# A change to a kernel

A Trainium2 kernel in raw Bass. Each change is traced through the code before it is run; then its result is given, and at the end why.

## The inputs

From the reference program:

~~~python
kernel_name = 'mk_adj_resnorm_d2_adj_r2_c49436'
_drawn_inputs = setup_inputs
def setup_inputs(seed: int=0):
    np.random.seed(seed)
    _w = jnp.asarray
    def _rec_inputs():
        import jax
        import jax.numpy as jnp
        _gk = jax.random.key(seed)
        x = -0.0005207 + 1.001 * jax.random.normal(jax.random.fold_in(_gk, 1), (4096, 128), jnp.float32)
        _w = (1.0 + jnp.arange(4096, dtype=jnp.float32)) ** (-0.5)
        _w = _w / _w.mean()
        _pij = jnp.clip(0.000488281 * _w[:, None] * _w[None, :], 0.0, 1.0)
        _a = jax.random.uniform(jax.random.fold_in(_gk, 2), (4096, 4096)) < _pij
        adj = _a.astype(jnp.int32)
        return (x, adj)
    x, adj = _rec_inputs()
    def _L0_gnn_setup():
        import jax, jax.numpy as jnp
        import numpy as np
        THETA = 0.5
        ALPHA = 0.2
        NEG_INF = -9000000000000000.0
        key = jax.random.key(seed)
        k1, k2, k3, k4, k5 = jax.random.split(key, 5)
        N, F_IN, F_OUT = (4096, 128, 128)
        h = jax.random.normal(k1, (N, F_IN), dtype=jnp.float32)
        adj = jax.random.randint(k2, (N, N), 0, 2, dtype=jnp.int32)
        cv_values = jax.random.uniform(k3, (N,), dtype=jnp.float32)
        g = 1.414
        bw = g * np.sqrt(6.0 / (F_IN + F_OUT))
        W = jax.random.uniform(k4, (F_IN, F_OUT), dtype=jnp.float32, minval=-bw, maxval=bw)
        ba = g * np.sqrt(6.0 / (2 * F_OUT + 1))
        a = jax.random.uniform(k5, (2 * F_OUT, 1), dtype=jnp.float32, minval=-ba, maxval=ba)
        return {'h': h, 'adj': adj, 'cv_values': cv_values, 'W': W, 'a': a}
    _L0_gnn_all = _L0_gnn_setup()
    _L0_gnn_in = {k: v for k, v in _L0_gnn_all.items() if k in ('cv_values', 'W', 'a')}
    del _L0_gnn_all
    def _L1_gnn_setup():
        import jax, jax.numpy as jnp
        import numpy as np
        N, D, H = (4096, 128, 128)
        KEEP_RATIO = 0.5
        TEMP = 1.0
        COS_EPS = 0.0001
        NEG = -9000000000000000.0
        def _cos_normalize(x):
            n = jnp.linalg.norm(x, axis=-1, keepdims=True)
            return x / jnp.maximum(n, COS_EPS)
        key = jax.random.key(seed)
        k1, k2, k3, k4 = jax.random.split(key, 4)
        features = jax.random.normal(k1, (N, D), dtype=jnp.float32)
        adj = jax.random.randint(k2, (N, N), 0, 2, dtype=jnp.int32)
        Wq = jax.random.normal(k3, (H, D), dtype=jnp.float32) * 0.001
        Wk = jax.random.normal(k4, (H, D), dtype=jnp.float32) * 0.001
        return {'features': features, 'adj': adj, 'Wq': Wq, 'Wk': Wk}
    _L1_gnn_all = _L1_gnn_setup()
    _L1_gnn_in = {k: v for k, v in _L1_gnn_all.items() if k in ('Wq', 'Wk')}
    del _L1_gnn_all
    return {'x': x, 'adj': adj, 'L0_gnn_cv_values': _L0_gnn_in['cv_values'], 'L0_gnn_W': _L0_gnn_in['W'], 'L0_gnn_a': _L0_gnn_in['a'], 'L1_gnn_Wq': _L1_gnn_in['Wq'], 'L1_gnn_Wk': _L1_gnn_in['Wk']}
def setup_inputs(seed=0):
    import zlib
    import numpy as np
    out = dict(_drawn_inputs(seed))
    spreads = {}
    factors = {}
    for name, (base, spread) in spreads.items():
        noise = np.random.default_rng([zlib.crc32(name.encode()), seed]).standard_normal(out[name].shape)
        drawn = base * np.exp(spread * noise) if base else spread * noise
        out[name] = jnp.asarray(drawn.astype(out[name].dtype))
    for name, factor in factors.items():
        out[name] = (out[name] * factor).astype(out[name].dtype)
    return out
~~~

## The kernel

This version passes the check below. Parts that the changes do not touch are left out, as marked.

~~~python
import concourse.bass as bass
from concourse import mybir
from contextlib import ExitStack
P = 128
ROWS = 512
SUBS = ROWS // P
CHUNK = 1024
THETA = 0.5
ALPHA = 0.2
NEG_INF = -9e15
EPS = 1e-5
COS_EPS = 1e-4
KEEP = 0.5
SPREAD = 60.0
EDGE = 255.0
QK_SCALE = 16.0
V_SCALE = 256.0
P_SHIFT = 5.0
LAG_0 = 3
LAG_1 = 3
NEWTON = 3
TINY = 1e-30
POW_GAP = 3
FINISH_GAP = 1
ROWS_AT = {0: (1, 1), 1: (1, 1), 2: (1, 1)}
FINISH_AT = {5: (2, 2), 10: (1, 1), 11: (1, 1), 12: (1, 1), 13: (1, 1)}
RSQRT_BITS = float(0x5F3759DF)
MASK_DOWN = 2.0 ** -20
MASK_STEP = 128.0
class Chain:
    def __init__(self, engine, sem, per):
        self.engine, self.sem, self.per, self.n, self.base = engine, sem, per, 0, 0
    def begin(self, turn):
        self.base, self.n = turn * self.per, 0
    def step(self, ins):
        ins.then_inc(self.sem, 1)
        self.n += 1
        assert self.n <= self.per
    def wait(self):
        self.engine.wait_ge(self.sem, self.base + self.n)
    def link(self, ins):
        self.step(ins)
        self.wait()
    def end(self):
        assert self.n == self.per, self.n
def build(nc, x, adj, cv, W, a, Wq, Wk, out, spread=SPREAD):
    fp32, fp16, i16, i32 = mybir.dt.float32, mybir.dt.float16, mybir.dt.int16, mybir.dt.int32
    u8 = mybir.dt.uint8
    ALU = mybir.AluOpType
    ACT = mybir.ActivationFunctionType
    AX = mybir.AxisListType.X
    N = x.shape[0]
    NT = N // P
    NB = N // ROWS
    QC = N // CHUNK
    UN = NT // 2
    UC = CHUNK // (2 * P)
    assert QC % 2 == 0 and NB % 2 == 0
    XG = NT // 4
    assert NB == 8
    def at(u):
        return u * UN // 16
    ctx = ExitStack()
    with ctx:
        def sb(name, shape, dt):
            return ctx.enter_context(nc.sbuf_tensor(name, shape, dt))
        def pb(name, shape, dt):
            return ctx.enter_context(nc.psum_tensor(name, shape, dt))
        def sem(name):
            return ctx.enter_context(nc.semaphore(name))
        XN = sb("x_rows", [P, NT, P], fp32)
        WH = sb("wh", [P, NT, P + 4], fp32)
        QK = sb("qk_t", [P, 4, N], fp16)
        VV = sb("v_parts", [P, 2, NT, P], fp16)
        RB = sb("r_rows", [P, N], fp32)
        STAGE = sb("stage", [P, 2, SUBS * CHUNK], i32)
        WORK = sb("work", [P, 6, 2 * ROWS], fp32)
        RN = sb("ratio_more", [P, 2, 2 * ROWS], fp32)
        MK = sb("edges_out", [P, QC, UC * 2 * ROWS], u8)
        OS = sb("out_t", [P, ROWS], fp32)
        ON = sb("out_rows", [P, SUBS, P + 2], fp32)
        H = sb("h", [P, SUBS, P], fp32)
        MN = sb("h_neg", [P, SUBS, P], fp32)
        EX = sb("h_exp", [P, SUBS, P], fp32)
        Y = sb("y", [P, SUBS, P], fp32)
        X1T = sb("x1_t", [P, ROWS], fp32)
        QKR = sb("qk_rows", [P, 2 * SUBS, P], fp32)
        SQ = sb("squares", [P, 2 * SUBS, P], fp32)
        DG = sb("diagonal", [P, P], fp32)
        NR = sb("norms", [P, 3, 2 * SUBS], fp32)
        ident = sb("ident", [P, P], fp32)
        ident16 = sb("ident16", [P, P], fp16)
        ones = sb("ones", [P, P], fp32)
        WX = sb("w_ext", [P, P + 2], fp32)
        WT = sb("w_t", [P, 3, P], fp32)
        WL = sb("w_raw", [P, 2, P], fp32)
        A2 = sb("a_cols", [P, 2], fp32)
        WA1 = sb("wa1_wide", [P, P], fp32)
        SX = sb("x_sums", [P, XG + 1], fp32)
        SXW = sb("x_sum_wide", [P, P], fp32)
        MWH = sb("mean_wh", [P, P], fp32)
        BD = sb("col_factors", [P, 2, NT], fp32)
        G = sb("g_rows", [P, 2, NT], fp32)
        ST = sb("stats", [P, 5], fp32)
        ST5 = sb("stats_row", [5, 1], fp32)
        SD = sb("stats_diag", [5, 5], fp32)
        SG = sb("stats_all", [P, 5], fp32)
        FL = sb("flag_parts", [P, 4], fp32)
        SH = sb("shifts", [P, 3], fp32)
        SC = sb("exp_scales", [P, 3], fp32)
        FLAG = sb("flag", [P, 1], i32)
        PB = sb("p_shift", [P, 1], fp32)
        HALF = sb("minus_half", [P, 2 * SUBS], fp32)
        J = sb("sums_matrix", [P, P + 1], fp32)
        S4 = sb("small", [P, 4, SUBS], fp32)
        MV = sb("mean_var", [P, 3, SUBS], fp32)
        BS = sb("bn", [P, SUBS, 6], fp32)
        RS = sb("rstd", [P, 3, SUBS], fp32)
        def nodes(rows):
            return rows.rearrange("(s p w) f -> p s (w f)", p=P, w=2)
        def twos(tiles):
            return tiles.rearrange("p (s w) f -> p s (w f)", w=2)
        XT = QK[:, 0:2, :].bitcast(fp32).rearrange("p a b -> p (a b)")
        T = pb("t_banks", [P, 2, 2, ROWS], fp32)
        X = pb("x_banks", [P, 4, ROWS], fp32)
        ADJ = STAGE[:, 1, :].bitcast(u8).rearrange("p (q c j) -> p q c j", q=QC, c=SUBS)
        WORDS = ADJ.bitcast(fp16)
        AT = T[:, :, :, :].bitcast(fp16).rearrange("p a b n -> p (a b) n")[:, :, 0:ROWS]
        ML = STAGE[:, 0, :].bitcast(u8).rearrange("p (q n) -> p q n", q=QC)
        EDGES = nc.dram_tensor("edges_t", (NB * QC, P, UC * 2 * ROWS), u8, kind="Internal").ap()
        R = [WORK[:, 0, :], WORK[:, 1, :], RN[:, 0, :], RN[:, 1, :]]
        WM = WORK[:, 2:6, :]
        def tiles(ap):
            return ap.rearrange("p (c f) -> p c f", f=P)
        E0 = X[:, 3, :]
        EL = X[:, 2:4, :].rearrange("p a (h n) -> p (a h) n", h=2)
        QB = X[:, 2:4, :]
        ACC = X[:, 0:2, :].rearrange("p a (h n) -> p (a h) n", h=2)
        V0 = WH[:, :, 2:P + 3]
        F1 = [X[:, 2, :], X[:, 3, :], T[:, 1, 0, :], T[:, 1, 1, :]] + [X[:, 2 + k % 2, :] for k in range(4)]
        x_in = [sem(f"x_in{k}") for k in range(4)]
        w_in, a_in, cv_in = sem("w_in"), sem("a_in"), sem("cv_in")
        adj_in = [sem(f"adj_in{q}") for q in range(QC)]
        consts, id0 = sem("consts"), sem("id0")
        wt_psum, wt_ready, wa_psum, wa_ready = sem("wt_psum"), sem("wt_ready"), sem("wa_psum"), sem("wa_ready")
        xt_psum, xt_ready, wh_psum, wh_ready = sem("xt_psum"), sem("xt_ready"), sem("wh_psum"), sem("wh_ready")
        stats_ready, stats_psum, stats_diag = sem("stats_ready"), sem("stats_psum"), sem("stats_diag")
        stats_all, shifts_ready = sem("stats_all"), sem("shifts_ready")
        bd_ready, v_scaled, g_ready = sem("bd_ready"), sem("v_scaled"), sem("g_ready")
        f1_psum, r_ready = sem("f1_psum"), sem("r_ready")
        sx_part, sx_chain, sx_ready, mean_psum = sem("sx_part"), sem("sx_chain"), sem("sx_ready"), sem("mean_psum")
        mask_go = sem("mask_go")
        t_ready, ratio_ready = sem("t_ready"), sem("ratio_ready")
        r_free = sem("r_free")
        mask_ready, mask_seen, pool_seen = sem("mask_ready"), sem("mask_seen"), sem("pool_seen")
        sp_seen = sem("sp_seen")
        mask_out = [sem(f"mask_out{q}") for q in range(QC)]
        mask_in = [sem(f"mask_in{q}") for q in range(QC)]
        w_ready, pv_done = sem("w_ready"), sem("pv_done")
        class Finish:
            def __init__(self, tag):
                self.os_ready = sem(f"os_ready{tag}")
                self.h_split = sem(f"h_split{tag}")
                self.ex_ready = sem(f"ex_ready{tag}")
                self.x1_ready = sem(f"x1_ready{tag}")
                self.x1t_psum = sem(f"x1t_psum{tag}")
                self.x1t_ready = sem(f"x1t_ready{tag}")
                self.qk_psum = sem(f"qk_psum{tag}")
                self.sq_ready = sem(f"sq_ready{tag}")
                self.var_ready = sem(f"var_ready{tag}")
                self.rstd_seed = sem(f"rstd_seed{tag}")
                self.norm_ready = sem(f"norm_ready{tag}")
                self.norm_seed = sem(f"norm_seed{tag}")
                self.inv_ready = sem(f"inv_ready{tag}")
                self.normed = sem(f"normed{tag}")
                self.qkt_psum = sem(f"qkt_psum{tag}")
                self.qkt_seen = sem(f"qkt_seen{tag}")
                self.qk_high = sem(f"qk_high{tag}")
                self.qk_done = sem(f"qk_done{tag}")
                self.chain = sem(f"finish_chain{tag}")
                self.qk_chain = sem(f"qk_chain{tag}")
        fin, gen = Finish(""), Finish("_wide")
        def steps(part, n):
            for _ in range(n):
                next(part, None)
        def whole(part):
            for _ in part:
                pass
        def fin_act_exp(act, f, e):
            act.wait_ge(f.h_split, e + 1)
            nc.scalar.activation(EX[:, :, :], MN[:, :, :], ACT.Exp).then_inc(f.ex_ready, 1)
        def fin_act_x1t(act, f, e):
            act.wait_ge(f.x1t_psum, e + 1)
            nc.scalar.copy(X1T[:, :], E0).then_inc(f.x1t_ready, 1)
            nc.scalar.copy(XN[:, bass.ds(e * SUBS, SUBS), :], Y[:, :, :])
            nc.scalar.activation(VV[:, 0, bass.ds(e * SUBS, SUBS), 0:P - 1], Y[:, :, 0:P - 1], ACT.Copy, scale=V_SCALE)
        def fin_act_squares(act, f, e):
            act.wait_ge(f.qk_psum, e + 1)
            nc.scalar.activation(SQ[:, :, :].rearrange("p c f -> p (c f)"), QB.rearrange("p a n -> p (a n)"),
                                 ACT.Square).then_inc(f.sq_ready, 1)
        def fin_act_scale(act, f, e):
            act.wait_ge(f.inv_ready, e + 1)
            rows = QB.rearrange("p a (h n) -> p (a h) n", n=P)
            for k in range(2 * SUBS):
                last = nc.scalar.activation(QKR[:, k, :], rows[:, k, :], ACT.Copy, scale=NR[:, 1, k:k + 1])
            last.then_inc(f.normed, 1)
        def fin_act_high(act, f, e):
            act.wait_ge(f.qkt_psum, e + 1)
            act.sem_inc(f.qkt_seen, 1)
            nc.scalar.activation(QK[:, 0:4:2, bass.ds(e * ROWS, ROWS)], QB, ACT.Copy, scale=QK_SCALE)\
                .then_inc(f.qk_high, 1)
        def fin_pool_rstd(pool, f, e):
            pool.wait_ge(f.var_ready, e + 1)
            pool.sem_inc(pool_seen, 1)
            pool.tensor_tensor(RS[:, 1, :], RS[:, 0, :], HALF[:, 0:SUBS], ALU.pow).then_inc(f.rstd_seed, 1)
        def fin_pool_norms(pool, f, e):
            pool.wait_ge(f.norm_ready, e + 1)
            pool.sem_inc(pool_seen, 1)
            pool.tensor_tensor(NR[:, 1, :], NR[:, 0, :], HALF[:, :], ALU.pow).then_inc(f.norm_seed, 1)
        def fin_pe_x1t(pe, f, e):
            pe.wait_ge(f.x1_ready, e + 1)
            for c in range(SUBS):
                last = nc.tensor.transpose(E0[:, c * P:(c + 1) * P], Y[:, c, :], ident[:, :])
            last.then_inc(f.x1t_psum, 1)
        def fin_pe_qk(pe, f, e):
            pe.wait_ge(f.x1t_ready, e + 1)
            for c in range(SUBS):
                last = nc.tensor.matmul(QB[:, c // 2, c % 2 * 2 * P:(c % 2 + 1) * 2 * P],
                                        X1T[:, c * P:(c + 1) * P], WT[:, 1:3, :].rearrange("p k n -> p (k n)"),
                                        start=True, stop=True)
            last.then_inc(f.qk_psum, 1)
        def fin_pe_qkt(pe, f, e):
            pe.wait_ge(f.normed, e + 1)
            for c in range(SUBS):
                for w in range(2):
                    last = nc.tensor.transpose(QB[:, w, c * P:(c + 1) * P], QKR[:, 2 * c + w, :], ident[:, :])
            last.then_inc(f.qkt_psum, 1)
# ... lines 238 to 252 left out
        RSQRT_STEPS = 2 + 3 * NEWTON
        def rsqrt(ch, v, y, t):
            ch.step(nc.vector.tensor_scalar(t.bitcast(i32), v.bitcast(i32), 1, None, ALU.logical_shift_right))
            yield
            ch.wait()
            ch.step(nc.vector.tensor_scalar(y.bitcast(i32), t.bitcast(i32), -1.0, RSQRT_BITS, ALU.mult, ALU.add))
            yield from newton(ch, v, y, t, NEWTON)
# ... lines 260 to 272 left out
        def seeded_rsqrt(dve, ch, v, y, t, ready, seed, e):
            nc.vector.nop().then_inc(ready, 1)
            for _ in range(POW_GAP):
                yield
            dve.wait_ge(seed, e + 1)
            yield from newton(ch, v, y, t, 1)
        NORM_STEPS = 6 + RSQRT_STEPS
        X1_STEPS = 6 + 3 + 2
        X1_STEPS_WIDE = 6 + RSQRT_STEPS + 2
        def norm(dve, ch, f, e):
            yield from norm_stats(ch)
            if f is fin:
                yield from seeded_rsqrt(dve, ch, RS[:, 0, :], RS[:, 1, :], RS[:, 2, :], f.var_ready, f.rstd_seed, e)
            else:
                yield from rsqrt(ch, RS[:, 0, :], RS[:, 1, :], RS[:, 2, :])
            yield from norm_rows(ch)
        def norm_stats(ch):
            for c in range(SUBS):
                last = nc.vector.bn_stats(BS[:, c, :], Y[:, c, :])
            ch.step(last)
            yield
            ch.wait()
            yield from norm_moments(ch)
# ... lines 296 to 312 left out
        def norm_rows(ch):
            for c in range(SUBS):
                last = nc.vector.tensor_scalar(Y[:, c, :], Y[:, c, :], MV[:, 0, c:c + 1], RS[:, 1, c:c + 1],
                                               ALU.subtract, ALU.mult)
            ch.step(last)
            yield
            ch.wait()
        QK_STEPS = 2 + 3
        QK_STEPS_WIDE = 2 + RSQRT_STEPS
        def fin_dve_normed(dve, f, e, ch):
            ch.begin(e)
            dve.wait_ge(f.sq_ready, e + 1)
            ch.step(nc.vector.tensor_reduce(NR[:, 0, :], SQ[:, :, :], AX, ALU.add))
            yield
# ... lines 327 to 340 left out
        def fin_dve_low(dve, f, e):
            dve.wait_ge(f.qk_high, e + 1)
            nc.vector.scalar_tensor_tensor(out=QK[:, 1:4:2, bass.ds(e * ROWS, ROWS)], in0=QB, scalar=QK_SCALE,
                                           in1=QK[:, 0:4:2, bass.ds(e * ROWS, ROWS)], op0=ALU.mult,
                                           op1=ALU.subtract).then_inc(f.qk_done, 1)
            yield
# ... lines 347 to 380 left out
        def load_edges(sp, b, q):
            sp.dma_start(ML[:, q, :], EDGES[bass.ds(b * QC + q, 1), :, :].rearrange("a p n -> p (a n)"))\
                .then_inc(mask_in[q], 16)
# ... lines 384 to 398 left out
        PH = WORK[:, 2:4, :].bitcast(fp16).rearrange("p a (s n) -> p (a s) n", s=2)
        PL = WORK[:, 4:6, :].bitcast(fp16).rearrange("p a (s n) -> p (a s) n", s=2)
        wide_in, rows_in, rows_free = sem("wide_in"), sem("rows_in"), sem("rows_free")
        f2_diag, f2_psum, f2_copied = sem("f2_diag"), sem("f2_psum"), sem("f2_copied")
# ... lines 403 to 407 left out
        AR = STAGE[:, 1, 0:N]
        PR = WORK[:, :, :].rearrange("p a b -> p (a b)")[:, 0:N]
        PT = RB
        SEQ = [(0, u) for u in range(12)] + [(1, u) for u in range(8)] \
            + [(0, u) for u in range(12, UN)] + [(1, u) for u in range(8, UN)]
        assert UN == 16
        def prime(slot):
            for h in range(2):
                last = nc.tensor.matmul(T[:, slot, h, :], ident16[:, :],
                                        VV[:, 0, 0:SUBS, :].rearrange("p c f -> p (c f)"), start=True, stop=False,
                                        skip_group_check=True)
            return last
        def seed(slot, q, i):
            return nc.scalar.activation(T[:, slot, :, :].rearrange("p h i -> p (h i)"),
                                        ML[:, q, i:i + 2 * ROWS], ACT.Copy, scale=MASK_STEP, bias=-EDGE * MASK_STEP)
        def first_seed(act, slot):
            act.wait_ge(primed, slot + 1)
            act.wait_ge(mask_in[0], 16)
            seed(slot, 0, slot * 2 * ROWS).then_inc(seeded, 1)
# ... lines 427 to 438 left out
            def keep_edges(b, q):
                sp.wait_ge(mask_ready, (b * QC + q + 1) * UC)
                sp.sem_inc(sp_seen, 1)
                sp.dma_start(EDGES[bass.ds(b * QC + q, 1), :, :].rearrange("a p n -> p (a n)"), MK[:, q, :])\
                    .then_inc(mask_out[q], 16)
# ... lines 444 to 469 left out
            def load(b, q):
                for c in range(0, SUBS, 2):
                    src = adj[bass.ds(b * ROWS + c * P, 2 * P), q * CHUNK:(q + 1) * CHUNK]
                    pool.dma_start(ADJ[:, q, c:c + 2, :], src.rearrange("(p w) j -> p w j", w=2))\
                        .then_inc(adj_in[q], 16)
# ... lines 475 to 516 left out
            def rows_factor(k, bank):
                act.wait_ge(f1_psum, k + 1)
                nc.scalar.activation(RB[:, k * ROWS:(k + 1) * ROWS], bank, ACT.Exp,
                                     bias=SH[:, 2:3], scale=SC[:, 1:2]).then_inc(r_ready, 1)
# ... lines 521 to 523 left out
            def ratio(b, u, first):
                if not (first and u < 4):
                    act.wait_ge(w_ready, b * UN + u - 3)
                    act.sem_inc(r_free, 1)
                for h in range(2):
                    jt = 2 * u + h
                    last = nc.scalar.activation(R[u % 4][:, h * ROWS:(h + 1) * ROWS],
                                                RB[:, bass.ds(b * ROWS, ROWS)], ACT.Copy,
                                                scale=BD[:, 1, jt:jt + 1])
                last.then_inc(ratio_ready, 1)
            def copy_out(e):
                act.wait_ge(pv_done, (e + 1) * UN)
                if not (isinstance(e, int) and e == 0):
                    act.wait_ge(fin.h_split, e)
                nc.scalar.copy(ON[:, :, 0:P + 1], ACC[:, :, 0:P + 1]).then_inc(fin.os_ready, 1)
# ... lines 539 to 577 left out
            def link(ins):
                own[0] += 1
                ins.then_inc(dve_chain, 1)
                dve.wait_ge(dve_chain, own[0])
# ... lines 582 to 622 left out
            def scale_rows(k):
                t = slice(k * NT // 4, (k + 1) * NT // 4)
                d = BD[:, 0, t].rearrange("p (t o) -> p t o", o=1).broadcast_to([P, NT // 4, P + 1])
                nc.vector.tensor_tensor(V0[:, t, :], V0[:, t, :], d, ALU.mult).then_inc(v_scaled, 1)
            def mean():
                dve.wait_ge(sx_part, XG)
                nc.vector.tensor_reduce(SX[:, XG:XG + 1], SX[:, 0:XG], AX, ALU.add).then_inc(sx_chain, 1)
                yield
                dve.wait_ge(sx_chain, 1)
                nc.vector.tensor_scalar(SXW[:, :], ones[:, :], SX[:, XG:XG + 1], None, ALU.mult).then_inc(sx_ready, 1)
                for _ in range(24):
                    yield
                dve.wait_ge(mean_psum, 1)
                nc.vector.tensor_scalar(MWH[:, :], X[:, 3, 0:P], 1.0 / N, None, ALU.mult).then_inc(sx_chain, 1)
                dve.wait_ge(sx_chain, 2)
                dve.wait_ge(g_ready, 1)
            def halves(ap):
                return ap.rearrange("p (h i) -> p h i", h=2)
# ... lines 641 to 661 left out
            def rows(e):
                yield from fin_dve_head(dve, e, hc)
                for _ in range(4):
                    yield
                yield from fin_dve_x1(dve, fin, e, xc)
# ... lines 667 to 697 left out
            def x_t(k):
                if k % 2 == 0:
                    pe.wait_ge(x_in[k // 2], 16)
                if k >= 2:
                    pe.wait_ge(xt_ready, k - 1)
                for c in range(4):
                    last = nc.tensor.transpose(X[:, k % 2, c * P:(c + 1) * P], XN[:, 4 * k + c, :], ident[:, :])
                last.then_inc(xt_psum, 1)
            def x_w(k):
                if k % 2 == 0:
                    pe.wait_ge(xt_ready, k // 2 + 1)
                if k >= 4:
                    pe.wait_ge(wh_ready, k - 3)
                for h in range(2):
                    last = nc.tensor.matmul(T[:, k // 2 % 2, k % 2, h * 256:h * 256 + P + 2],
                                            XT[:, (2 * k + h) * P:(2 * k + h + 1) * P], WX[:, 0:P + 2],
                                            start=True, stop=True)
                last.then_inc(wh_psum, 1)
            def spread_f1(k):
                nc.tensor.matmul(F1[k], WA1[:, :], XT[:, k * ROWS:(k + 1) * ROWS],
                                 start=True, stop=True).then_inc(f1_psum, 1)
# ... lines 719 to 739 left out
            def transposes(b, u, first):
                g = b * UN + u
                q = u // UC
                if u % UC == 0:
                    pe.wait_ge(adj_in[q], 32 * (b + 1))
                if not (first and u < 4):
                    pe.wait_ge(w_ready, g - 3)
                j = u % UC * P
                for c in range(SUBS):
                    last = nc.tensor.transpose(AT[:, u % 4, c * P:(c + 1) * P], WORDS[:, q, c, j:j + P], ident16[:, :])
                last.then_inc(t_ready, 1)
# ... lines 751 to 760 left out
                    for c in range(SUBS):
                        i = h * ROWS + c * P
                        last = nc.tensor.matmul(ACC[:, c, 0:P + 1], WM[:, u % 4, i:i + P], V0[:, jt, :],
                                                start=(jt == 0 and c % 2 == 0), stop=(jt == NT - 1),
                                                skip_group_check=True)
                last.then_inc(pv_done, 1)
            def first_pairs():
                transposes(0, 0, True)
                transposes(0, 1, True)
                for k in range(2):
                    pe.wait_ge(r_ready, k + 1)
                    spread_f1(4 + k)
                for k in range(2):
                    sums(0, k, True)
                    pe.wait_ge(r_ready, k + 3)
                    transposes(0, k + 2, True)
                transposes(0, 4, True)
            assert LAG_0 == 3
            def run_block(b, behind):
                if behind == 0:
                    first_pairs()
                for u in range(LAG_0 + 2 if behind == 0 else 0, UN):
                    if u != LAG_0 + 1:
                        transposes(b, u, behind == 0)
                    if u == LAG_0:
                        transposes(b, u + 1, behind == 0)
                    if behind == 0 and 5 <= u < 7:
                        pe.wait_ge(r_ready, u)
                        spread_f1(u + 1)
                    if u >= LAG_0:
                        sums(b, u - LAG_0, behind == 0)
                    elif behind > 0:
                        sums(b - 1, UN + u - LAG_0, behind == 1)
                    if u == at(9) and behind == 0:
                        pe.wait_ge(r_ready, NB)
                        pe.wait_ge(sx_ready, 1)
                        nc.tensor.matmul(X[:, 3, 0:P], SXW[:, :], WX[:, 2:P + 2], start=True, stop=True)\
                            .then_inc(mean_psum, 1)
                    if u == at(1) and behind > 1:
                        pe.wait_ge(fin.qk_done, b - 1)
                        fin_pe_x1t(pe, fin, b - 2)
                    if u == at(2) and behind > 1:
                        fin_pe_qk(pe, fin, b - 2)
                    if u == at(13) and behind > 1:
                        fin_pe_qkt(pe, fin, b - 2)
            run_block(0, 0)
            run_block(1, 1)
            with pe.Fori(2, NB) as b:
                run_block(b, 2)
            sums(NB - 1, UN - 3, False)
            pe.wait_ge(w_ready, NB * UN - 2)
            prime(0).then_inc(primed, 1)
            sums(NB - 1, UN - 2, False)
            pe.wait_ge(fin.qk_done, NB - 1)
            fin_pe_x1t(pe, fin, NB - 2)
            sums(NB - 1, UN - 1, False)
            prime(1).then_inc(primed, 1)
            fin_pe_qk(pe, fin, NB - 2)
            return flag[0]
        def columns(t):
            return slice(t // 2 * 2 * P + t % 2, (t // 2 + 1) * 2 * P, 2)
        def general_sp(sp):
            sp.wait_ge(pv_done, NB * UN)
            sp.wait_ge(fin.os_ready, NB)
            sp.wait_ge(mask_ready, NB * UN)
            sp.wait_ge(seeded, 2)
            sp.sem_inc(wide_seen, 1)
            with sp.Fori(0, NB) as e:
                for c in range(SUBS):
                    sp.wait_ge(rows_free, e * SUBS + c + 1)
                    src = adj[bass.ds(e * ROWS + c // 2 * 2 * P, 2 * P), :].rearrange("(p w) j -> p w j", w=2)
                    sp.dma_start(AR, src[:, c % 2, :]).then_inc(rows_in, 16)
            sp.wait_ge(wide_done, 2)
        def general_act(act):
            def rows(e):
                    for c in range(SUBS):
                        act.wait_ge(att_ready, e * SUBS + c + 1)
                        nc.scalar.activation(PR, PT[:, :], ACT.Exp, bias=S4[:, 0, 0:1],
                                             accum_out=S4[:, 1, 0:1]).then_inc(p_ready, 1)
                        for k in range(NT // 4):
                            act.wait_ge(pt_psum, (e * SUBS + c) * (NT // 4) + k + 1)
                            if k == 0:
                                act.wait_ge(p_ready, e * SUBS + c + 1)
                            nc.scalar.copy(PT[:, k * ROWS:(k + 1) * ROWS], T[:, k // 2 % 2, k % 2, :])\
                                .then_inc(pt_copied, 1)
            act.wait_ge(pv_done, NB * UN)
            act.wait_ge(fin.os_ready, NB)
            act.wait_ge(mask_ready, NB * UN)
            act.wait_ge(seeded, 2)
            act.sem_inc(wide_seen, 1)
            with act.Fori(0, NB - 2) as e:
                rows(e)
                fin_act_exp(act, gen, e)
                fin_act_x1t(act, gen, e)
                fin_act_squares(act, gen, e)
                fin_act_scale(act, gen, e)
                fin_act_high(act, gen, e)
            rows(NB - 2)
            fin_act_exp(act, gen, NB - 2)
            fin_act_x1t(act, gen, NB - 2)
            fin_act_squares(act, gen, NB - 2)
            rows(NB - 1)
            act.wait_ge(primed_again, 1)
            for slot in range(2):
                last = seed(slot, 0, slot * 2 * ROWS)
            last.then_inc(wide_done, 1)
            act.wait_ge(wide_done, 2)
        def general_dve(dve):
            wc, tc = Chain(dve, wide_chain, 1), Chain(dve, tile_chain, 8)
            xc = Chain(dve, gen.chain, X1_STEPS_WIDE)
            qc = Chain(dve, gen.qk_chain, QK_STEPS_WIDE)
            def rows(e):
                    for c in range(SUBS):
                        t = e * SUBS + c
                        tc.begin(t)
                        tc.step(nc.vector.tensor_scalar(S4[:, 2, 0:1], G[:, 0, bass.ds(t, 1)], THETA, None, ALU.mult))
                        tc.link(nc.vector.tensor_scalar(PR, F2B, WH[:, bass.ds(t, 1), 0:1]
                                                        .rearrange("p a b -> p (a b)"), None, ALU.add))
                        tc.link(nc.vector.scalar_tensor_tensor(out=PR, in0=PR, scalar=ALPHA, in1=PR,
                                                               op0=ALU.mult, op1=ALU.max))
                        tc.link(nc.vector.tensor_scalar(PR, PR, S4[:, 2, 0:1], None, ALU.add))
                        dve.wait_ge(rows_in, 16 * (t + 1))
                        nc.vector.tensor_scalar(PT[:, :], AR, -1.0, -NEG_INF, ALU.add, ALU.mult)
                        tc.link(nc.vector.tensor_tensor(PR, PR, AR, ALU.mult))
                        tc.link(nc.vector.tensor_tensor(PT[:, :], PT[:, :], PR, ALU.add))
                        tc.link(nc.vector.reduce_max(S4[:, 3, 0:1], PT[:, :], AX))
                        nc.vector.tensor_scalar(S4[:, 0, 0:1], S4[:, 3, 0:1], -1.0, None, ALU.mult)\
                            .then_inc(att_ready, 1)
                        dve.sem_inc(rows_free, 1)
                        dve.wait_ge(hp_psum, t + 1)
                        tc.link(nc.vector.reciprocal(S4[:, 2, 1:2], S4[:, 1, 0:1]))
                        nc.vector.tensor_scalar(H[:, c, :], X[:, 0, 0:P], S4[:, 2, 1:2], None, ALU.mult)\
                            .then_inc(hp_read, 1)
                        tc.end()
                    dve.wait_ge(hp_read, (e + 1) * SUBS)
            dve.wait_ge(pv_done, NB * UN)
            dve.wait_ge(fin.os_ready, NB)
            dve.wait_ge(mask_ready, NB * UN)
            dve.wait_ge(seeded, 2)
            dve.sem_inc(wide_seen, 1)
            for q in range(QC):
                dve.wait_ge(mask_out[q], 16 * NB)
            for t in range(NT):
                dve.wait_ge(f2_psum, t)
                nc.vector.tensor_scalar(DG[:, :], ident[:, :], WH[:, t, 1:2], None, ALU.mult)\
                    .then_inc(f2_diag, 1)
                dve.wait_ge(f2_psum, t + 1)
                nc.vector.tensor_copy(F2B[:, columns(t)], X[:, 3, 0:P]).then_inc(f2_copied, 1)
            dve.wait_ge(f2_copied, NT)
            dve.sem_inc(rows_free, 1)
            def chain(e):
                dve.wait_ge(wide_in, 16 * (e + 1))
                nc.vector.tensor_scalar(MN[:, :, :].rearrange("p c f -> p (c f)"),
                                        H[:, :, :].rearrange("p c f -> p (c f)"), 0.0, None, ALU.min)\
                    .then_inc(gen.h_split, 1)
                whole(fin_dve_x1(dve, gen, e, xc))
            with dve.Fori(0, NB - 2) as e:
                rows(e)
                chain(e)
                whole(fin_dve_normed(dve, gen, e, qc))
                whole(fin_dve_low(dve, gen, e))
            rows(NB - 2)
            chain(NB - 2)
            rows(NB - 1)
            nc.vector.memset(ON[:, :, P:P + 1], 1.0)
            nc.vector.tensor_copy(ON[:, :, 0:P], H[:, :, :]).then_inc(wide_done, 1)
            dve.wait_ge(wide_done, 2)
        def general_pool(pool):
            pool.wait_ge(pv_done, NB * UN)
            pool.wait_ge(fin.os_ready, NB)
            pool.wait_ge(mask_ready, NB * UN)
            pool.wait_ge(seeded, 2)
            pool.sem_inc(wide_seen, 1)
            with pool.Fori(0, NB - 1) as e:
                pool.dma_start(twos(XN[:, bass.ds(e * SUBS, SUBS), :]), nodes(x[bass.ds(e * ROWS, ROWS), :]))\
                    .then_inc(wide_in, 16)
                pool.wait_ge(wide_in, 16 * (e + 1))
            pool.wait_ge(wide_done, 2)
        def general_pe(pe):
            def rows(e):
                    for c in range(SUBS):
                        t = e * SUBS + c
                        pe.wait_ge(p_ready, t + 1)
                        for k in range(NT // 4):
                            if k >= 4:
                                pe.wait_ge(pt_copied, t * (NT // 4) + k - 3)
                            for n in range(4):
                                j = 4 * k + n
                                last = nc.tensor.transpose(T[:, k // 2 % 2, k % 2, n * P:(n + 1) * P],
                                                           PR[:, columns(j)], ident[:, :])
                            last.then_inc(pt_psum, 1)
                        pe.wait_ge(pt_copied, (t + 1) * (NT // 4))
                        for j in range(NT):
                            last = nc.tensor.matmul(X[:, 0, 0:P], PT[:, j * P:(j + 1) * P], WH[:, j, 2:P + 2],
                                                    start=(j == 0), stop=(j == NT - 1))
                        last.then_inc(hp_psum, 1)
            pe.wait_ge(pv_done, NB * UN)
            pe.wait_ge(fin.os_ready, NB)
            pe.wait_ge(mask_ready, NB * UN)
            pe.wait_ge(seeded, 2)
            pe.sem_inc(wide_seen, 1)
            for t in range(NT):
                pe.wait_ge(f2_diag, t + 1)
                pe.wait_ge(f2_copied, t)
                nc.tensor.matmul(X[:, 3, 0:P], ones[:, :], DG[:, :], start=True, stop=True)\
                    .then_inc(f2_psum, 1)
            pe.wait_ge(f2_copied, NT)
            with pe.Fori(0, NB - 2) as e:
                rows(e)
                fin_pe_x1t(pe, gen, e)
                fin_pe_qk(pe, gen, e)
                fin_pe_qkt(pe, gen, e)
            rows(NB - 2)
            fin_pe_x1t(pe, gen, NB - 2)
            fin_pe_qk(pe, gen, NB - 2)
            rows(NB - 1)
            for slot in range(2):
                last = prime(slot)
            last.then_inc(primed_again, 1)
            pe.wait_ge(wide_done, 2)
        def attention_sp(sp):
            def store(e):
                sp.wait_ge(y_ready, e + 1)
                sp.dma_start(nodes(out[bass.ds(e * ROWS, ROWS), :]), twos(Y[:, :, :])).then_inc(out_done, 16)
            def chunks(b, used):
                for q in range(QC):
                    sp.wait_ge(mask_out[q], 16 * NB)
                    sp.wait_ge(seeded, used(q))
                    sp.sem_inc(sp_seen, 1)
                    load_edges(sp, b, q)
            chunks(1, lambda q: SEQ.index((0, (q + 1) * UC - 1)) + 1)
            with sp.Fori(2, NB) as b:
                chunks(b, lambda q: (b - 1) * UN + (q + 1) * UC)
                store(b - 2)
            store(NB - 2)
            for k in range(2):
                sp.wait_ge(last_rows[k], 1)
                half = out[(NB - 1) * ROWS + k * 2 * P:(NB - 1) * ROWS + (k + 1) * 2 * P, :]
                sp.dma_start(nodes(half), twos(EX[:, 2 * k:2 * k + 2, :])).then_inc(out_done, 16)
            sp.wait_ge(out_done, 16 * (NB + 1))
        def attention_act(act):
            def next_seed(b, u, slot):
                q, i = u // UC, u % UC * 2 * ROWS
                if u % UC == 0:
                    act.wait_ge(mask_in[q], 16 * (b + 1))
                seed(slot, q, i).then_inc(seeded, 1)
            def unit(g, slot, ring, first, after):
                act.wait_ge(s_ready, g + 1)
                if not first:
                    act.wait_ge(split_done, g - 3)
                nc.scalar.activation(P32[ring], T[:, slot, :, :].rearrange("p h i -> p (h i)"), ACT.Exp,
                                     scale=1.0 / (QK_SCALE * QK_SCALE), bias=PB[:, 0:1]).then_inc(exp_done, 1)
                act.wait_ge(exp_done, g + 1)
                if after is not None:
                    next_seed(*after, slot)
            def copy_out(e, k, done):
                act.wait_ge(pv2_done, done)
                nc.scalar.copy(OS[:, :], X[:, k, :]).then_inc(os2_ready, 1)
            def mixed(e, step):
                if step == 0:
                    act.wait_ge(inv_den, e + 1)
                    act.sem_inc(y_free, 1)
                if step < 2:
                    for c in range(2 * step, 2 * step + 2):
                        nc.scalar.activation(H[:, c, 0:P - 1], E0[:, c * P:(c + 1) * P - 1], ACT.Copy,
                                             scale=S4[:, 2, c:c + 1], accum_out=S4[:, 3, c:c + 1])
                else:
                    if not (isinstance(e, int) and e == 0):
                        act.wait_ge(out_done, 16 * e)
                        act.sem_inc(y_free, 1)
                    for c in range(SUBS):
                        last = nc.scalar.activation(Y[:, c, :], XN[:, bass.ds(e * SUBS + c, 1), :]
                                                    .rearrange("p a f -> p (a f)"), ACT.Copy, scale=S4[:, 1, c:c + 1])
                    last.then_inc(parts_ready, 1)
            def rest(p):
                if p == 1:
                    fin_act_exp(act, fin, NB - 1)
                if p == 3:
                    fin_act_scale(act, fin, NB - 2)
                if p == 6:
                    fin_act_high(act, fin, NB - 2)
                if p == 10:
                    fin_act_x1t(act, fin, NB - 1)
                if p == 12:
                    fin_act_squares(act, fin, NB - 1)
                if p == 16:
                    fin_act_scale(act, fin, NB - 1)
                if p == 19:
                    fin_act_high(act, fin, NB - 1)
                if p == 28:
                    copy_out(0, 0, 24)
                if 29 <= p < 32:
                    mixed(0, p - 29)
            for p in range(2 * UN):
                rest(p)
                unit(p, p % 2, p % 4, p < 4, SEQ[p + 2] if p + 2 < 2 * UN else (2, p + 2 - 2 * UN))
            def pair(bb, last):
                for k in range(2):
                    b = 2 * bb + k
                    for u in range(UN):
                        more = (b, u + 2) if u + 2 < UN else None if last and k == 1 else (b + 1, u + 2 - UN)
                        unit(b * UN + u, u % 2, u % 4, False, more)
                        if u == at(3):
                            copy_out(b - 1, 1 - k, b * UN)
                        if at(7) <= u < at(10):
                            mixed(b - 1, u - at(7))
            with act.Fori(1, NB // 2 - 1) as bb:
                pair(bb, False)
            pair(NB // 2 - 1, True)
            act.wait_ge(pv2_done, NB * UN)
            nc.scalar.copy(OS[:, 0:2 * P], X[:, 1, 0:2 * P]).then_inc(os2_ready, 1)
            nc.scalar.copy(OS[:, 2 * P:], X[:, 1, 2 * P:]).then_inc(last_half, 1)
            act.wait_ge(last_scale, 1)
            for c in range(SUBS):
                nc.scalar.activation(EX[:, c, :], XN[:, (NB - 1) * SUBS + c, :], ACT.Copy, scale=S4[:, 1, c:c + 1])\
                    .then_inc(last_part, 1)
            nc.scalar.activation(NR[:, 2, 0:SUBS], ones[:, 0:SUBS], ACT.Sqrt)
            act.wait_ge(last_var, 1)
            nc.scalar.activation(RS[:, 2, :], RS[:, 0, :], ACT.Sqrt).then_inc(last_root, 1)
            act.wait_ge(last_shift, 1)
            for c in range(2, SUBS):
                last = nc.scalar.activation(EX[:, c, :], EX[:, c, :], ACT.Identity, bias=S4[:, 0, c:c + 1],
                                            scale=RS[:, 1, c:c + 1])
            last.then_inc(last_rows[1], 1)
        def attention_pool(pool):
            fin_pool_norms(pool, fin, NB - 2)
            fin_pool_rstd(pool, fin, NB - 1)
            fin_pool_norms(pool, fin, NB - 1)
            with pool.Fori(0, NB - 1) as e:
                fin_pool_rstd(pool, last_norm, e)
        def attention_dve(dve):
            oc, sc = Chain(dve, out_chain, 11), Chain(dve, rows_chain, 4)
            def unit(g, slot, first, part, n, m):
                dve.wait_ge(exp_done, g + 1)
                if not first:
                    dve.wait_ge(pv2_done, g - 3)
                nc.vector.tensor_copy(PH[:, slot, :], P32[slot]).then_inc(hi_done, 1)
                steps(part, n)
                dve.wait_ge(hi_done, g + 1)
                nc.vector.tensor_tensor(PL[:, slot, :], P32[slot], PH[:, slot, :], ALU.subtract)\
                    .then_inc(split_done, 1)
                steps(part, m)
            def finish(e):
                oc.begin(e)
                dve.wait_ge(prop_psum, e + 1)
                den = E0.rearrange("p (c f) -> p c f", f=P)[:, :, P - 1]
                oc.step(nc.vector.tensor_scalar(S4[:, 0, :], den, 0.0, None, ALU.is_equal))
                yield
                oc.wait()
                oc.step(nc.vector.tensor_tensor(S4[:, 1, :], den, S4[:, 0, :], ALU.add))
                yield
                oc.wait()
                oc.step(nc.vector.reciprocal(S4[:, 2, :], S4[:, 1, :]))
                yield
                oc.wait()
                oc.step(nc.vector.tensor_scalar(S4[:, 1, :], S4[:, 0, :], 1.0 - KEEP, 1.0 + KEEP, ALU.mult, ALU.add))
                oc.wait()
                nc.vector.nop().then_inc(inv_den, 1)
                for _ in range(FINISH_GAP):
                    yield
                dve.wait_ge(parts_ready, e + 1)
                oc.step(nc.vector.tensor_scalar(H[:, :, P - 1], S4[:, 3, :], -1.0, None, ALU.mult))
                yield
                oc.wait()
                yf = Y[:, :, :].rearrange("p c f -> p (c f)")
                oc.step(nc.vector.scalar_tensor_tensor(out=yf, in0=H[:, :, :].rearrange("p c f -> p (c f)"),
                                                       scalar=1.0 - KEEP, in1=yf, op0=ALU.mult, op1=ALU.add))
                yield
                oc.wait()
                yield from norm_stats(oc)
                nc.vector.nop().then_inc(last_norm.var_ready, 1)
                oc.end()
            def finish_rows(e):
                sc.begin(e)
                dve.wait_ge(last_norm.rstd_seed, e + 1)
                yield from newton(sc, RS[:, 0, :], RS[:, 1, :], RS[:, 2, :], 1)
                yield from norm_rows(sc)
                nc.vector.nop().then_inc(y_ready, 1)
                sc.end()
            def last_block():
                lc = Chain(dve, last_chain, 20)
                dve.wait_ge(last_psum, 1)
                den = EL[:, :, P]
                lc.step(nc.vector.tensor_scalar(S4[:, 1, :], den, 0.0, 1.0 - KEEP, ALU.is_equal, ALU.mult))
                lc.step(nc.vector.tensor_scalar(S4[:, 0, :], den, 1.0 / (1.0 - KEEP), TINY, ALU.mult, ALU.max))
                lc.wait()
                nc.vector.tensor_scalar(S4[:, 1, :], S4[:, 1, :], 1.0 + KEEP, None, ALU.add).then_inc(last_scale, 1)
                lc.link(nc.vector.reciprocal(S4[:, 2, :], S4[:, 0, :]))
                def row(c):
                    dve.wait_ge(last_part, c + 1)
                    lc.step(nc.vector.scalar_tensor_tensor(out=EX[:, c, :], in0=EL[:, c, 0:P], scalar=S4[:, 2, c:c + 1],
                                                           in1=EX[:, c, :], op0=ALU.mult, op1=ALU.add))
                def stats(c):
                    lc.step(nc.vector.bn_stats(BS[:, c, :], EX[:, c, :]))
                row(0)
                for c in range(1, SUBS):
                    row(c)
                    dve.wait_ge(last_chain, lc.n - 1)
                    stats(c - 1)
                lc.wait()
                stats(SUBS - 1)
# ... lines 1162 to 1203 left out
            def scores(b, u, g, slot):
                pe.wait_ge(seeded, g + 1)
                khi, klo = QK[:, 2, bass.ds(b * ROWS, ROWS)], QK[:, 3, bass.ds(b * ROWS, ROWS)]
                for h in range(2):
                    jt = 2 * u + h
                    s = T[:, slot, h, :]
                    qhi, qlo = QK[:, 0, jt * P:(jt + 1) * P], QK[:, 1, jt * P:(jt + 1) * P]
                    nc.tensor.matmul(s, qhi, khi, start=False, stop=False, skip_group_check=True)
                    nc.tensor.matmul(s, qhi, klo, start=False, stop=False, skip_group_check=True)
                    last = nc.tensor.matmul(s, qlo, khi, start=False, stop=False, skip_group_check=True)
                last.then_inc(s_ready, 1)
            def sums(u, g, slot, k):
                pe.wait_ge(split_done, g + 1)
                for h in range(2):
                    jt = 2 * u + h
                    i = slice(h * ROWS, (h + 1) * ROWS)
                    nc.tensor.matmul(X[:, k, :], VV[:, 0, jt, :], PH[:, slot, i], start=(jt == 0), stop=False)
                    nc.tensor.matmul(X[:, k, :], VV[:, 0, jt, :], PL[:, slot, i], start=False, stop=False)
                    last = nc.tensor.matmul(X[:, k, :], VV[:, 1, jt, :], PH[:, slot, i], start=False,
                                            stop=(jt == NT - 1))
                last.then_inc(pv2_done, 1)
            def head(e):
                pe.wait_ge(os2_ready, e + 1)
                for c in range(SUBS):
                    last = nc.tensor.transpose(E0[:, c * P:(c + 1) * P], OS[:, c * P:(c + 1) * P], ident[:, :])
                last.then_inc(prop_psum, 1)
# ... lines 1230 to 1276 left out
            def _(sp):
                wide = opening_sp(sp)
                with sp.If(wide > 0):
                    general_sp(sp)
                attention_sp(sp)
            @block.gpsimd
            def _(pool):
                wide = opening_pool(pool)
                with pool.If(wide > 0):
                    general_pool(pool)
                attention_pool(pool)
            @block.scalar
            def _(act):
                wide = opening_act(act)
                with act.If(wide > 0):
                    general_act(act)
                attention_act(act)
            @block.vector
            def _(dve):
                wide = opening_dve(dve)
                with dve.If(wide > 0):
                    general_dve(dve)
                attention_dve(dve)
            @block.tensor
            def _(pe):
                wide = opening_pe(pe)
                with pe.If(wide > 0):
                    general_pe(pe)
                attention_pe(pe)
_INS = ['x', 'adj', 'L0_gnn_cv_values', 'L0_gnn_W', 'L0_gnn_a', 'L1_gnn_Wq', 'L1_gnn_Wk']
def kernel(**inputs):
# ... lines 1308 to 1313 left out
    for name in _INS:
        a = _np.ascontiguousarray(inputs[name])
        arrays[f"in_{name}_dram"] = a
        args.append(nc.dram_tensor(f"in_{name}_dram", a.shape, _mybir.dt.from_np(a.dtype), kind="ExternalInput").ap())
    out = nc.dram_tensor("out_0_dram", inputs["x"].shape, _mybir.dt.float32, kind="ExternalOutput").ap()
# ... lines 1319 to 1322 left out
~~~

## The check

Each version is built for the chip and then run in the instruction-level simulator with its race detector on. The run must end, and the outputs must be finite and agree with the reference within bounds. A version can fail by a data race, a semaphore race, a deadlock, NaN or inf, wrong values, a read of memory that it has not written, or a refusal by the build. The simulator fills memory that was never written with NaN and refuses most reads of bytes that still belong to an earlier tile.

## Change 1, to the kernel above

~~~diff
--- before.py
+++ after.py
@@ -11,7 +11,7 @@
 EPS = 1e-5
 COS_EPS = 1e-4
 KEEP = 0.5
-SPREAD = 60.0
+SPREAD = 1.0
 EDGE = 255.0
 QK_SCALE = 16.0
 V_SCALE = 256.0
~~~

### Trace

1. The diff has one hunk: `SPREAD = 60.0` becomes `SPREAD = 1.0`. It is the default of `spread` in `build`. No shape, bank, tag or index changes; the constant can reach the run-time flag that `opening_*` return as `wide`. The comparison itself is left out.

2. What are the logits' sizes? `W` is uniform within 1.414·sqrt(6/256) ≈ 0.216, deviation 0.125; over 128 features of x, each entry of Wh has deviation about 1.41. `a` has deviation about 0.125, so f1 and f2 each have deviation about 2 and span about 15 over 4096 nodes. A bound of 60 holds; a bound of 1 does not. If the hidden test compares a span with `spread`, every engine now takes `If(wide > 0)` and runs `general_*`. So the question moves to whether that branch is sound.

3. Entry: all five engines wait `pv_done` at NB·UN = 128, `os_ready` at 8, `mask_ready` at 128 and `seeded` at 2, then add to `wide_seen`. These are reached by the opening regardless of the branch. Exit: `wide_done` gets 1 from ACT's second seed and 1 from DVE's `tensor_copy` into ON; all five wait for 2. The sum matches.

4. Does the f2 pass close? t=0: DVE waits `f2_psum` 0, writes DG, increments `f2_diag` to 1; PE waits `f2_diag` 1 and `f2_copied` 0, writes X bank 3, increments `f2_psum` to 1; DVE copies. t=1: DG waits `f2_psum` 1, PE waits `f2_copied` 1. t=31 ends with both at 32. DG and the bank are both guarded.

5. Does the row handshake close? DVE adds one to `rows_free`; SP waits 1 for t=0, loads AR and `rows_in` reaches 16. DVE waits 16·(t+1), so one DMA is in flight on that semaphore. The next `rows_free` follows `tc.link` of the readers of AR. At t=31 SP waits 32; DVE reaches that after t=30. AR is 4096 int32, exactly STAGE half 1; ML, the other half, stays intact for attention.

6. Is the chain of 8 exact? Steps: theta product 1, add 2, leaky 3, shift 4, mask product 5, sum 6, maximum 7, reciprocal 8. `tc.end()` agrees. The unlinked PT write is before link 5 on the same queue, whose waiting increment comes later; DVE is a strict FIFO queue by the Trainium skill.

7. ACT and PE per row: `att_ready` t+1 lets Exp write PR in place of DVE's last values; `p_ready` t+1 lets PE transpose; k=4 waits `pt_copied` at 8t+1, so a T bank is copied out before reuse. PT's first overwrite is after `p_ready`, when Exp has read it. The product waits `pt_copied` 8(t+1), and DVE waits `hp_psum` t+1 before touching S4 or PT again.

8. May the product for t+1 overwrite X bank 0 before DVE reads t? It needs `p_ready` t+2, hence `att_ready` t+2, which DVE issues after the H read and after further linked steps. In-order DVE execution closes it.

9. Values: adj is 0 or 1, so PT is the logit or −9e15. A row without edges gives equal weights, the reference's result. `accum_out` sums positive terms of at least one, so the reciprocal is finite.

10. Block finishing: `chain(e)` waits `wide_in` 16(e+1), so XN holds original x before residual use, though the fast path had overwritten it. The `gen` semaphores are separate from `fin`, and count from e=0. Six full passes plus block 6 up to squares match the point where attention's `rest(3)` resumes `fin_act_scale` for block 6. Last-block `rows` use X bank 0 and T, leaving QB in banks 2 and 3.

11. Does attention inherit proper scores? PE runs `prime` on both slots after the last transposes, ACT waits `primed_again` 1, then seeds both slots without touching `seeded`, which stays 2. ON receives H and denominator 1 for `rest`'s final block.

12. F2B, P32, the opening's order of `fin_act_x1t` and the wide norm bodies are left out, so their overlap is not judged.

13. The riskiest new access is PE's reuse of the primed T banks; the entry wait on `seeded` 2, `primed_again` and the `wide_done` wait close it. The printed branch counts out consistently and computes the same function by a slower route. The forecast is a pass, with remaining doubt from the unprinted parts.

Verdict before the run: it passes the check (chance of passing: 77 in 100).

### Result

The version failed with a data race.

~~~text
PsumBankConflict: PSUM bank conflict (core 0): Activation READ(x_banks) and the earlier PE WRITE(x_banks) both use PSUM bank 7, partitions 0-31, and nothing orders them: the earlier instruction is PE instruction #1724 and engine Activation is only synchronized with PE instructions through #1723.
Prior Instruction I-5370 :  PE Matmult wait:S[f2_copied]>=0 out=[dt.float32@x_banks_set+1536:[[2048, 128], [1, 128]]] in=[dt.float32@diagonal_set:[[128, 128], [1, 128]], dt.float32@ones_set:[[128, 128], [1, 128]]] start_tensor_calc=True stop_tensor_calc=True tile_size=(128, 128) tile_position=(0, 0)  update:S[f2_psum]++1
Current Instruction I-1104 : ACT Activation wait:S[qk_psum]>=7 out=[dt.float32@squares_set:[[1024, 128], [1, 1024]]] in=[dt.float32@x_banks_set+1024:[[2048, 128], [1, 1024]], 0, 1, 0] func=ActivationFunctionType.Square  update:S[sq_ready]++1
~~~

## Trying a fix

The Prior line is `general_pe`'s matmul at t=0: `f2_copied`>=0, offset 1536, hence `X[:, 3]`. The Current line is `fin_act_squares(act, fin, NB - 2)`: `qk_psum`>=7, reading 1024 columns from offset 1024, hence `X[:, 2:4]`. PE wrote those scores in the opening, then entered the branch that `SPREAD = 1.0` opens. Its waits on `pv_done`, `os_ready`, `mask_ready` and `seeded` do not count this Square, so the f2 product can overwrite bank 3 under it. The Square's own `sq_ready` reaches NB-1 = 7, so PE must wait for that before f2. Pool's entry has the same gap: `fin_act_x1t` copies into XN after `x1t_ready`, and Pool rewrites XN. That copy likely precedes `copy_out`, but the same wait covers it in any case.

~~~diff
--- before.py
+++ after.py
@@ -931,4 +931,5 @@
             pool.wait_ge(mask_ready, NB * UN)
             pool.wait_ge(seeded, 2)
+            pool.wait_ge(fin.sq_ready, NB - 1)
             pool.sem_inc(wide_seen, 1)
             with pool.Fori(0, NB - 1) as e:
@@ -959,4 +960,5 @@
             pe.wait_ge(mask_ready, NB * UN)
             pe.wait_ge(seeded, 2)
+            pe.wait_ge(fin.sq_ready, NB - 1)
             pe.sem_inc(wide_seen, 1)
             for t in range(NT):
~~~

The seventh `sq_ready` increment belongs to the Square itself, so bank 3 is read before PE writes it. ACT needs nothing from the general branch to reach it, so no deadlock follows. The eighth increment comes from the same engine after the seven counted ones, so the count is safe. The remaining risk is a second fault in the wide branch, whose norm bodies and aliases F2B and P32 are left out. Chance of passing: 72 in 100.

The patched version passed the check.

The Current line's call waits for `qk_psum` at e + 1 = 7, so e is 6 and the call is `fin_act_squares(act, fin, NB - 2)`, whose increment takes `sq_ready` to the 7 that the patch waits for. The run confirms that the PE wait closes the reported conflict; the patched version was not run on a chip. The Pool wait was not tested alone. That "Pool's entry has the same gap" is a guess at the left-out order of ACT's opening: if `fin_act_x1t` precedes `copy_out`, as the try thinks likely, `os_ready` already orders the copy, and the first hunk, in `general_pool`, only gives up an overlap of Pool's loads with the Square.

## Why change 1 failed

By the PSUM page of the Trainium skill, overlapping accesses by two engines to one bank and quadrant raise `PSUM_COLLISION` and mostly give readers wrong data, so on a chip the run can end with an error if the two overlap (not run). The Square's wrong values would likely not reach the output, since `fin_act_squares(act, gen, e)` writes all of `SQ` again in the branch; the lines of DVE that read the first squares are not printed. Before the change the branch was not taken. The next PE write of `QB` was then likely `fin_pe_qkt`, which waits for `normed`; its call in `attention_pe` is not printed.

The trace in hindsight. Step 4 went wrong. It concluded "DG and the bank are both guarded" after following only `f2_diag`, `f2_psum` and `f2_copied`, which order the f2 pass against itself. It assumed that bank 3 of `X` was idle on entry.

`fin_pe_qk(pe, fin, NB - 2)`, printed just before `return flag[0]`, showed otherwise. So did `rest(3)`, which resumes block 6 at `fin_act_scale`: the squares of block 6 belong to the opening.

Step 3 listed the entry waits without asking which of them follows ACT's last opening read. `seeded` 2 cannot be relied on, since `first_seed(act, 1)` precedes `fin_act_squares(act, fin, NB - 2)` on ACT. Step 10 counted the squares of `gen`, not those of `fin`.

Step 13 named the primed T banks as the riskiest access, while the failing one was the first matmul of the branch. Step 2's inference that the branch is entered was right, and the message confirms it.

To carry over. When a changed constant switches on a branch that all engines enter, list the operations on each engine that may still be pending at the branch, and check that the branch's first accesses to each PSUM bank and quadrant are ordered, directly or through other waits, after the other engines' pending accesses there, reads included. In SBUF the same check is due where the bytes overlap and at least one side writes. Semaphores that count only the branch's own work do not give this order when neither the engine with the pending access nor one that has waited for it raises them, as ACT raises none of `f2_diag`, `f2_psum` and `f2_copied` here.
